# Join and cut mask rows of the edge plan: their width in SBUF and their store to the DRAM table that the attention supertiles read

A Trainium2 kernel in Tile, reviewed for correctness before it was run.

## The reference

~~~python
import numpy as np
import jax
import jax.numpy as jnp
def _softmax(x, axis=-1):
    return jax.nn.softmax(x, axis=axis)
def _gelu(x):
    return jax.nn.gelu(x, approximate=True)
def _silu(x):
    return jax.nn.silu(x)
def _sigmoid(x):
    return jax.nn.sigmoid(x)
def _layernorm(x, axis=-1, eps=1e-05):
    m = jnp.mean(x, axis=axis, keepdims=True)
    v = jnp.var(x, axis=axis, keepdims=True)
    return (x - m) / jnp.sqrt(v + eps)
def _scatter_add(tgt, idx, src, axis=0):
    return tgt.at[idx].add(src)
def _segment_sum(src, seg, n):
    return jax.ops.segment_sum(src, seg, n)
kernel_name = 'mk_gps_d1_gnn_r8_8fad8c'
def setup_inputs(seed: int=0):
    np.random.seed(seed)
    _w = jnp.asarray
    def _rec_inputs():
        import jax
        import jax.numpy as jnp
        _gk = jax.random.key(seed)
        x = -0.0006008 + 1.001 * jax.random.normal(jax.random.fold_in(_gk, 1), (6250, 256), jnp.float32)
        src = jax.random.randint(jax.random.fold_in(_gk, 2), (200000,), 0, 6250, jnp.int32)
        dst = jnp.minimum((6250 * jax.random.uniform(jax.random.fold_in(_gk, 3), (200000,)) ** 2.0).astype(jnp.int32), 49999)
        _o = jnp.argsort(dst, stable=True)
        src = src[_o]
        dst = dst[_o]
        return (x, src, dst)
    x, src, dst = _rec_inputs()
    def _L0_gnn_setup():
        import jax, jax.numpy as jnp
        import numpy as np
        N = 1250
        E = 40000
        IN_DIM = 256
        HID = 256
        HEADS = 4
        NEG_SLOPE = 0.2
        LN_EPS = 1e-05
        def _gat_conv(h, src, dst, W, att_src, att_dst, bias, heads, concat):
            n = h.shape[0]
            d = W.shape[1] // heads
            xh = (h @ W).reshape(n, heads, d)
            a_s = (xh * att_src).sum(-1)
            a_d = (xh * att_dst).sum(-1)
            alpha = jax.nn.leaky_relu(a_s[src] + a_d[dst], NEG_SLOPE)
            amax = jax.ops.segment_max(alpha, dst, num_segments=n)
            e = jnp.exp(alpha - amax[dst])
            z = jax.ops.segment_sum(e, dst, num_segments=n)
            alpha = e / (z[dst] + 1e-16)
            out = jax.ops.segment_sum(xh[src] * alpha[:, :, None], dst, num_segments=n)
            out = out.reshape(n, heads * d) if concat else out.mean(axis=1)
            return out + bias
        def _layernorm(x, g, b):
            mu = x.mean(-1, keepdims=True)
            var = ((x - mu) ** 2).mean(-1, keepdims=True)
            return (x - mu) / jnp.sqrt(var + LN_EPS) * g + b
        key = jax.random.key(seed)
        ks = jax.random.split(key, 24)
        def p(k, shape, fan_in):
            return jax.random.normal(k, shape, jnp.float32) / np.sqrt(fan_in).astype(np.float32)
        dh = HID // HEADS
        inp = {'x': jax.random.normal(ks[0], (N, IN_DIM), jnp.float32), 'edge_index': jax.random.randint(ks[1], (2, E), 0, N, jnp.int32), 'W0': p(ks[2], (IN_DIM, HID), IN_DIM), 'att_src0': p(ks[3], (HEADS, dh), dh), 'att_dst0': p(ks[4], (HEADS, dh), dh), 'bias0': jnp.zeros((HID,), jnp.float32), 'ln_g0': jnp.ones((HID,), jnp.float32), 'ln_b0': jnp.zeros((HID,), jnp.float32), 'W1': p(ks[5], (HID, HID), HID), 'att_src1': p(ks[6], (HEADS, dh), dh), 'att_dst1': p(ks[7], (HEADS, dh), dh), 'bias1': jnp.zeros((HID,), jnp.float32), 'ln_g1': jnp.ones((HID,), jnp.float32), 'ln_b1': jnp.zeros((HID,), jnp.float32), 'W2': p(ks[8], (HID, HID), HID), 'att_src2': p(ks[9], (1, HID), HID), 'att_dst2': p(ks[10], (1, HID), HID), 'bias2': jnp.zeros((HID,), jnp.float32), 'ln_g2': jnp.ones((HID,), jnp.float32), 'ln_b2': jnp.zeros((HID,), jnp.float32)}
        return inp
    _L0_gnn_all = _L0_gnn_setup()
    _L0_gnn_in = {k: v for k, v in _L0_gnn_all.items() if k in ('W0', 'att_src0', 'att_dst0', 'bias0', 'ln_g0', 'ln_b0', 'W1', 'att_src1', 'att_dst1', 'bias1', 'ln_g1', 'ln_b1', 'W2', 'att_src2', 'att_dst2', 'bias2', 'ln_g2', 'ln_b2')}
    del _L0_gnn_all
    def _L0_mix_setup():
        import jax, jax.numpy as jnp
        import numpy as np
        N, F, C, H = (32, 512, 256, 8)
        D = C // H
        EPS_ATTN = 1e-06
        EPS_LN = 1e-05
        def layer_norm(x, g, b):
            mu = jnp.mean(x, axis=-1, keepdims=True)
            var = jnp.var(x, axis=-1, keepdims=True)
            return (x - mu) * jax.lax.rsqrt(var + EPS_LN) * g + b
        key = jax.random.key(seed)
        ks = jax.random.split(key, 8)
        s = 1.0 / np.sqrt(C)
        return {'x': jax.random.normal(ks[0], (N, F, C), jnp.float32), 'Wqkv': jax.random.uniform(ks[1], (3 * C, C), jnp.float32, -s, s), 'ln1_g': jnp.ones((C,), jnp.float32), 'ln1_b': jnp.zeros((C,), jnp.float32), 'W1': jax.random.uniform(ks[2], (C, C), jnp.float32, -s, s), 'b1': jax.random.uniform(ks[3], (C,), jnp.float32, -s, s), 'W2': jax.random.uniform(ks[4], (C, C), jnp.float32, -s, s), 'b2': jax.random.uniform(ks[5], (C,), jnp.float32, -s, s), 'ln2_g': jnp.ones((C,), jnp.float32), 'ln2_b': jnp.zeros((C,), jnp.float32)}
    _L0_mix_all = _L0_mix_setup()
    _L0_mix_in = {k: v for k, v in _L0_mix_all.items() if k in ('Wqkv', 'ln1_g', 'ln1_b', 'W1', 'b1', 'W2', 'b2', 'ln2_g', 'ln2_b')}
    del _L0_mix_all
    def _L0_ffn_setup():
        import jax, jax.numpy as jnp
        import numpy as np
        E = 8
        K = 2
        D = 256
        H = 512
        DOUT = 256
        EPS = 1e-05
        key = jax.random.key(seed)
        ks = jax.random.split(key, 9)
        s = 0.02
        return {'x': jax.random.normal(ks[0], (4, 1024, D), jnp.float32), 'gamma': 1.0 + 0.05 * jax.random.normal(ks[1], (D,), jnp.float32), 'beta': 0.05 * jax.random.normal(ks[2], (D,), jnp.float32), 'Wr': 0.01 * jax.random.normal(ks[3], (D, E), jnp.float32), 'br': jnp.zeros((E,), jnp.float32), 'W1': s * jax.random.normal(ks[4], (E, D, H), jnp.float32), 'b1': s * jax.random.normal(ks[5], (E, H), jnp.float32), 'W2': s * jax.random.normal(ks[6], (E, H, DOUT), jnp.float32), 'b2': s * jax.random.normal(ks[7], (E, DOUT), jnp.float32)}
    _L0_ffn_all = _L0_ffn_setup()
    _L0_ffn_in = {k: v for k, v in _L0_ffn_all.items() if k in ('gamma', 'beta', 'Wr', 'br', 'W1', 'b1', 'W2', 'b2')}
    del _L0_ffn_all
    return {'x': x, 'src': src, 'dst': dst, 'L0_gnn_W0': _L0_gnn_in['W0'], 'L0_gnn_att_src0': _L0_gnn_in['att_src0'], 'L0_gnn_att_dst0': _L0_gnn_in['att_dst0'], 'L0_gnn_bias0': _L0_gnn_in['bias0'], 'L0_gnn_ln_g0': _L0_gnn_in['ln_g0'], 'L0_gnn_ln_b0': _L0_gnn_in['ln_b0'], 'L0_gnn_W1': _L0_gnn_in['W1'], 'L0_gnn_att_src1': _L0_gnn_in['att_src1'], 'L0_gnn_att_dst1': _L0_gnn_in['att_dst1'], 'L0_gnn_bias1': _L0_gnn_in['bias1'], 'L0_gnn_ln_g1': _L0_gnn_in['ln_g1'], 'L0_gnn_ln_b1': _L0_gnn_in['ln_b1'], 'L0_gnn_W2': _L0_gnn_in['W2'], 'L0_gnn_att_src2': _L0_gnn_in['att_src2'], 'L0_gnn_att_dst2': _L0_gnn_in['att_dst2'], 'L0_gnn_bias2': _L0_gnn_in['bias2'], 'L0_gnn_ln_g2': _L0_gnn_in['ln_g2'], 'L0_gnn_ln_b2': _L0_gnn_in['ln_b2'], 'L0_mix_Wqkv': _L0_mix_in['Wqkv'], 'L0_mix_ln1_g': _L0_mix_in['ln1_g'], 'L0_mix_ln1_b': _L0_mix_in['ln1_b'], 'L0_mix_W1': _L0_mix_in['W1'], 'L0_mix_b1': _L0_mix_in['b1'], 'L0_mix_W2': _L0_mix_in['W2'], 'L0_mix_b2': _L0_mix_in['b2'], 'L0_mix_ln2_g': _L0_mix_in['ln2_g'], 'L0_mix_ln2_b': _L0_mix_in['ln2_b'], 'L0_ffn_gamma': _L0_ffn_in['gamma'], 'L0_ffn_beta': _L0_ffn_in['beta'], 'L0_ffn_Wr': _L0_ffn_in['Wr'], 'L0_ffn_br': _L0_ffn_in['br'], 'L0_ffn_W1': _L0_ffn_in['W1'], 'L0_ffn_b1': _L0_ffn_in['b1'], 'L0_ffn_W2': _L0_ffn_in['W2'], 'L0_ffn_b2': _L0_ffn_in['b2']}
def reference(x, src, dst, L0_gnn_W0, L0_gnn_att_src0, L0_gnn_att_dst0, L0_gnn_bias0, L0_gnn_ln_g0, L0_gnn_ln_b0, L0_gnn_W1, L0_gnn_att_src1, L0_gnn_att_dst1, L0_gnn_bias1, L0_gnn_ln_g1, L0_gnn_ln_b1, L0_gnn_W2, L0_gnn_att_src2, L0_gnn_att_dst2, L0_gnn_bias2, L0_gnn_ln_g2, L0_gnn_ln_b2, L0_mix_Wqkv, L0_mix_ln1_g, L0_mix_ln1_b, L0_mix_W1, L0_mix_b1, L0_mix_W2, L0_mix_b2, L0_mix_ln2_g, L0_mix_ln2_b, L0_ffn_gamma, L0_ffn_beta, L0_ffn_Wr, L0_ffn_br, L0_ffn_W1, L0_ffn_b1, L0_ffn_W2, L0_ffn_b2):
    import jax
    import jax.numpy as jnp
    def _L0_gnn_ref(x, edge_index, W0, att_src0, att_dst0, bias0, ln_g0, ln_b0, W1, att_src1, att_dst1, bias1, ln_g1, ln_b1, W2, att_src2, att_dst2, bias2, ln_g2, ln_b2):
        import jax, jax.numpy as jnp
        import numpy as np
        N = 1250
        E = 40000
        IN_DIM = 256
        HID = 256
        HEADS = 4
        NEG_SLOPE = 0.2
        LN_EPS = 1e-05
        def _gat_conv(h, src, dst, W, att_src, att_dst, bias, heads, concat):
            n = h.shape[0]
            d = W.shape[1] // heads
            xh = (h @ W).reshape(n, heads, d)
            a_s = (xh * att_src).sum(-1)
            a_d = (xh * att_dst).sum(-1)
            alpha = jax.nn.leaky_relu(a_s[src] + a_d[dst], NEG_SLOPE)
            amax = jax.ops.segment_max(alpha, dst, num_segments=n)
            e = jnp.exp(alpha - amax[dst])
            z = jax.ops.segment_sum(e, dst, num_segments=n)
            alpha = e / (z[dst] + 1e-16)
            out = jax.ops.segment_sum(xh[src] * alpha[:, :, None], dst, num_segments=n)
            out = out.reshape(n, heads * d) if concat else out.mean(axis=1)
            return out + bias
        def _layernorm(x, g, b):
            mu = x.mean(-1, keepdims=True)
            var = ((x - mu) ** 2).mean(-1, keepdims=True)
            return (x - mu) / jnp.sqrt(var + LN_EPS) * g + b
        n = x.shape[0]
        loop = jnp.arange(n, dtype=edge_index.dtype)
        src = jnp.concatenate([edge_index[0], loop])
        dst = jnp.concatenate([edge_index[1], loop])
        layers = [(W0, att_src0, att_dst0, bias0, ln_g0, ln_b0, HEADS, True), (W1, att_src1, att_dst1, bias1, ln_g1, ln_b1, HEADS, True), (W2, att_src2, att_dst2, bias2, ln_g2, ln_b2, 1, False)]
        h = x
        for i, (W, a_s, a_d, b, g, be, heads, concat) in enumerate(layers):
            h_new = _layernorm(_gat_conv(h, src, dst, W, a_s, a_d, b, heads, concat), g, be)
            if i > 0:
                h_new = h_new + h
            h = jax.nn.relu(h_new)
        return h
    def _L0_mix_ref(x, Wqkv, ln1_g, ln1_b, W1, b1, W2, b2, ln2_g, ln2_b):
        import jax, jax.numpy as jnp
        import numpy as np
        N, F, C, H = (32, 512, 256, 8)
        D = C // H
        EPS_ATTN = 1e-06
        EPS_LN = 1e-05
        def layer_norm(x, g, b):
            mu = jnp.mean(x, axis=-1, keepdims=True)
            var = jnp.var(x, axis=-1, keepdims=True)
            return (x - mu) * jax.lax.rsqrt(var + EPS_LN) * g + b
        n, f, c = x.shape
        qkv = jnp.einsum('nfc,oc->nfo', x, Wqkv)
        q, k, v = jnp.split(qkv, 3, axis=-1)
        q = q.reshape(n, f, H, D)
        k = k.reshape(n, f, H, D)
        v = v.reshape(n, f, H, D)
        q = jax.nn.elu(q) + 1.0
        k = jax.nn.elu(k) + 1.0
        kv = jnp.einsum('nshd,nshm->nhmd', k, v)
        ksum = jnp.sum(k, axis=1)
        z = 1.0 / (jnp.einsum('nlhd,nhd->nlh', q, ksum) + EPS_ATTN)
        t = jnp.einsum('nlhd,nhmd,nlh->nlhm', q, kv, z)
        t = t.reshape(n, f, c)
        x1 = layer_norm(t + x, ln1_g, ln1_b)
        h = jax.nn.gelu(jnp.einsum('nfc,oc->nfo', x1, W1) + b1, approximate=False)
        y = jnp.einsum('nfc,oc->nfo', h, W2) + b2
        return layer_norm(y + x1, ln2_g, ln2_b)
    def _L0_ffn_ref(x, gamma, beta, Wr, br, W1, b1, W2, b2):
        import jax, jax.numpy as jnp
        import numpy as np
        E = 8
        K = 2
        D = 256
        H = 512
        DOUT = 256
        EPS = 1e-05
        mu = jnp.mean(x, axis=-1, keepdims=True)
        var = jnp.mean(jnp.square(x - mu), axis=-1, keepdims=True)
        xn = (x - mu) * jax.lax.rsqrt(var + EPS) * gamma + beta
        logits = jnp.einsum('bsd,de->bse', xn, Wr) + br
        top_vals, top_idx = jax.lax.top_k(logits, K)
        w = jax.nn.softmax(top_vals, axis=-1)
        w_full = jnp.einsum('bsk,bske->bse', w, jax.nn.one_hot(top_idx, E, dtype=w.dtype))
        y = jnp.zeros(x.shape[:-1] + (DOUT,), x.dtype)
        for e in range(E):
            h = jax.nn.gelu(jnp.einsum('bsd,dh->bsh', xn, W1[e]) + b1[e], approximate=False)
            y_e = jnp.einsum('bsh,hd->bsd', h, W2[e]) + b2[e]
            y = y + y_e * w_full[..., e, None]
        return y
    edge_index = jnp.stack([src, dst])
    xn = _layernorm(x, axis=-1)
    x = x + _L0_gnn_ref(xn, edge_index, L0_gnn_W0, L0_gnn_att_src0, L0_gnn_att_dst0, L0_gnn_bias0, L0_gnn_ln_g0, L0_gnn_ln_b0, L0_gnn_W1, L0_gnn_att_src1, L0_gnn_att_dst1, L0_gnn_bias1, L0_gnn_ln_g1, L0_gnn_ln_b1, L0_gnn_W2, L0_gnn_att_src2, L0_gnn_att_dst2, L0_gnn_bias2, L0_gnn_ln_g2, L0_gnn_ln_b2) + _L0_mix_ref(xn[None], L0_mix_Wqkv, L0_mix_ln1_g, L0_mix_ln1_b, L0_mix_W1, L0_mix_b1, L0_mix_W2, L0_mix_b2, L0_mix_ln2_g, L0_mix_ln2_b)[0]
    x = x + _L0_ffn_ref(_layernorm(x, axis=-1)[None], L0_ffn_gamma, L0_ffn_beta, L0_ffn_Wr, L0_ffn_br, L0_ffn_W1, L0_ffn_b1, L0_ffn_W2, L0_ffn_b2)[0]
    return x
_drawn_inputs = setup_inputs
def setup_inputs(seed=0):
    import zlib
    import numpy as np
    out = dict(_drawn_inputs(seed))
    spreads = {'L0_gnn_bias0': (0.0, 0.1),
     'L0_gnn_ln_g0': (1.0, 0.2),
     'L0_gnn_ln_b0': (0.0, 0.1),
     'L0_gnn_bias1': (0.0, 0.1),
     'L0_gnn_ln_g1': (1.0, 0.2),
     'L0_gnn_ln_b1': (0.0, 0.1),
     'L0_gnn_bias2': (0.0, 0.1),
     'L0_gnn_ln_g2': (1.0, 0.2),
     'L0_gnn_ln_b2': (0.0, 0.1),
     'L0_mix_ln1_g': (1.0, 0.2),
     'L0_mix_ln1_b': (0.0, 0.1),
     'L0_mix_ln2_g': (1.0, 0.2),
     'L0_mix_ln2_b': (0.0, 0.1),
     'L0_ffn_br': (0.0, 0.342)}
    factors = {'L0_gnn_att_dst1': 5.868,
     'L0_gnn_att_src2': 3.795,
     'L0_gnn_att_dst2': 8.0,
     'L0_mix_Wqkv': 8.0,
     'L0_mix_b1': 8.0,
     'L0_mix_b2': 3.89,
     'L0_ffn_gamma': 8.0,
     'L0_ffn_beta': 8.0,
     'L0_ffn_Wr': 3.58,
     'L0_ffn_b1': 25.101,
     'L0_ffn_b2': 8.0}
    for name, (base, spread) in spreads.items():
        noise = np.random.default_rng([zlib.crc32(name.encode()), seed]).standard_normal(out[name].shape)
        drawn = base * np.exp(spread * noise) if base else spread * noise
        out[name] = jnp.asarray(drawn.astype(out[name].dtype))
    for name, factor in factors.items():
        out[name] = (out[name] * factor).astype(out[name].dtype)
    return out
~~~

## The kernel before

This version produced NaN or inf:

~~~text
NonfiniteError: joins_106 has 8 nan elements, 2.0202020202020203%
~~~

Parts that the change does not touch are left out, as marked.

~~~python
from contextlib import ExitStack
import concourse.bass as bass
import concourse.tile as tile
from concourse import mybir
from concourse._compat import with_exitstack
F32 = mybir.dt.float32
BF16 = mybir.dt.bfloat16
I32 = mybir.dt.int32
AF = mybir.ActivationFunctionType
OP = mybir.AluOpType
AX = mybir.AxisListType
PS = bass.MemoryType.PSUM
P = 128
N = 6250
NB = 49
NE = 200000
SP = 125
SC = 1600
JB = 13
ROWS = JB * P
SU = 32
NS = 52
NT = NS * SU
SUB = 8
HALF = 16
PAD_DST = 8192
C = 256
HEADS = 4
E = 8
HID = 512
LOW = -1e30
SLOPE = 0.2
LN_EPS = 1e-5
GRP = 4
def counting_sort(tc, pools, consts, key, n_bins, pay, out_rows, tag):
    nc = tc.nc
    sp, psum = pools
    cnt = sp.tile([SP, n_bins], F32, name=f"cnt{tag}")
    junk = sp.tile([SP, SC], F32, name="sort_scan")
# ... lines 40 to 42 left out
    p_tot = psum.tile([SP, P], F32, name="p_sort")
    nc.tensor.matmul(p_tot[:, :n_bins], consts["ones"][:SP, :SP], cnt, start=True, stop=True)
    tot = sp.tile([SP, n_bins], F32, name=f"tot{tag}")
    nc.vector.tensor_copy(tot, p_tot[:, :n_bins])
    end = sp.tile([SP, n_bins], F32, name=f"end{tag}")
    nc.vector.tensor_tensor_scan(end, tot, tot, 0.0, op0=OP.add, op1=OP.max)
    off = sp.tile([SP, n_bins], F32, name=f"off{tag}")
    nc.vector.tensor_sub(off, end, tot)
    p_base = psum.tile([SP, P], F32, name="p_sort")
    nc.tensor.matmul(p_base[:, :n_bins], consts["before"][:SP, :SP], cnt, start=True, stop=True)
    nc.vector.tensor_add(off, off, p_base[:, :n_bins])
    pos = sp.tile([SP, SC], F32, name="sort_pos")
    nc.vector.memset(pos, 0.0)
    for k in range(n_bins):
        mask = sp.tile([SP, SC], F32, name="sort_mask")
        nc.vector.tensor_scalar(mask, key, float(k), None, op0=OP.is_equal)
        run = sp.tile([SP, SC], F32, name="sort_scan")
        nc.vector.tensor_tensor_scan(run, mask, mask, off[:, k:k + 1], op0=OP.add, op1=OP.max)
        nc.vector.copy_predicated(pos, mask.bitcast(I32), run)
    pos_i = sp.tile([SP, SC], I32, name="sort_pos_i")
    nc.vector.tensor_scalar(pos_i, pos, -1.0, None, op0=OP.add)
    group = f"scatter{tag}"
    for c in range(SC):
# ... lines 66 to 68 left out
        if c:
            tc.declare_no_dep(st.ins, group=group, reason="no two edges have one place")
        tc.add_to_no_dep_group(group, st.ins)
def sort_edges(tc, consts, src, dst, rows2, by_lo, by_node, flat):
    nc = tc.nc
    with tc.tile_pool(name="sort", bufs=1) as sp, \
            tc.tile_pool(name="sort_ps", bufs=1, space=PS) as sps:
        pay = sp.tile([SP, SC, 2], I32, name="pay")
        for i, a in enumerate((src, dst)):
            col = sp.tile([SP, SC], I32, name="key_i")
            nc.sync.dma_start(col, a.rearrange("(p e) -> p e", e=SC))
            nc.vector.tensor_copy(pay[:, :, i], col)
        key = sp.tile([SP, SC], F32, name="key")
        for tag, rows in (("_lo", by_lo), ("_hi", by_node)):
            if tag == "_hi":
                pay = sp.tile([SP, SC, 2], I32, name="pay")
                nc.sync.dma_start(pay, by_lo.rearrange("(p c) t -> p c t", p=SP))
            key_i = sp.tile([SP, SC], I32, name="key_i")
# ... lines 87 to 92 left out
        pay = sp.tile([SP, SC, 2], I32, name="pay")
        nc.sync.dma_start(pay, by_node.rearrange("(p c) t -> p c t", p=SP))
        for i in range(2):
            col = sp.tile([SP, SC], I32, name="key_i")
# ... lines 97 to 106 left out
def unordered(tc, tmp, psum, consts, dst):
    nc = tc.nc
    d = tmp.tile([SP, SC + 1], I32, name="ord_d")
# ... lines 110 to 113 left out
    fall = tmp.tile([SP, SC], F32, name="ord_f")
    nc.vector.tensor_tensor(fall, d[:, 1:], d[:, :SC], op=OP.is_lt)
    s = tmp.tile([SP, 1], F32, name="ord_s")
    nc.vector.tensor_reduce(s, fall, axis=AX.X, op=OP.add)
    pt = psum.tile([P, 512], F32, name="ps_a")
    nc.tensor.matmul(pt[:1, :1], s, consts["ones"][:SP, 0:1], start=True, stop=True)
    n = tmp.tile([1, 1], I32, name="ord_n")
    nc.vector.tensor_copy(n, pt[:1, :1])
    return n
def make_consts(tc, cp):
    nc = tc.nc
    consts = {}
    d = cp.tile([P, P], F32, name="d")
# ... lines 127 to 129 left out
    for name, op in (("ident", OP.is_equal), ("before", OP.is_gt)):
        t = cp.tile([P, P], F32, name=name)
        nc.vector.tensor_scalar(t, d, 0.0, None, op0=op)
        consts[name] = t
    ones = cp.tile([P, P], F32, name="ones")
    nc.vector.memset(ones, 1.0)
    lane = cp.tile([P, P], F32, name="lane")
    nc.gpsimd.iota(lane, pattern=[[1, P]], base=0, channel_multiplier=0,
                   allow_small_or_imprecise_dtypes=True)
    pidx = cp.tile([P, 1], F32, name="pidx")
# ... lines 140 to 143 left out
    hrow = cp.tile([HEADS, hs], F32, name="hrow")
    a = cp.tile([HEADS, hs], F32, name="hrow_a")
# ... lines 146 to 149 left out
    hcol = cp.tile([P, HEADS], F32, name="hcol")
    b = cp.tile([P, HEADS], F32, name="hcol_a")
# ... lines 152 to 155 left out
    cmask = cp.tile([P, SU], F32, name="cmask")
# ... lines 157 to 162 left out
def make_plan(tc, kp, tmp, psum, consts, rows2, cut_rows, lane_rows, joins):
# ... lines 164 to 167 left out
    def small(shape, name, dt=F32):
        return tmp.tile(shape, dt, name=name)
# ... lines 170 to 178 left out
                            th[:, :, None].to_broadcast([P, nth, JB]), op=OP.is_lt)
    nbelow = small([P, nth], "nbelow")
    nc.vector.tensor_reduce(nbelow, below, axis=AX.X, op=OP.add)
    pt = psum.tile([P, 512], F32, name="ps_a")
    nc.tensor.matmul(pt[:nth, :1], nbelow, ones[:, 0:1], start=True, stop=True)
    kc = small([nth, 1], "kc")
    nc.vector.tensor_copy(kc, pt[:nth, :1])
    kci = small([nth, 1], "kci", I32)
    nc.vector.tensor_copy(kci, kc)
    table = rows2.rearrange("r s e -> r (s e)")
    drow = small([nth, 2 * P], "drow", I32)
    nc.gpsimd.indirect_dma_start(out=drow, out_offset=None, in_=table,
                                 in_offset=bass.IndirectOffsetOnAxis(ap=kci[:, 0:1], axis=0))
    drf = small([nth, P], "drf")
    nc.vector.tensor_copy(drf, drow[:, P:])
    thp = small([nth, 1], "thp")
    nc.vector.tensor_scalar(thp, pidx[:nth], float(P), None, op0=OP.mult)
    junk = small([nth, P], "junk")
    cnt = small([nth, 1], "cnt")
    nc.vector.tensor_scalar(junk, drf, thp, None, op0=OP.is_lt, op1=OP.add, accum_out=cnt)
    start = small([nth, 1], "start")
    nc.vector.scalar_tensor_tensor(start, kc, float(P), cnt, op0=OP.mult, op1=OP.add)
    nextm = small([P, P], "nextm")
    nc.vector.tensor_scalar(nextm, d, -1.0, None, op0=OP.is_equal)
    pt = psum.tile([P, 512], F32, name="ps_a")
    nc.tensor.matmul(pt[:NB, :1], nextm[:nth, :NB], start, start=True, stop=True)
    stop = small([NB, 1], "stop")
    nc.vector.tensor_copy(stop, pt[:NB, :1])
    kf_i, kl_i = small([NB, 1], "kf_i", I32), small([NB, 1], "kl_i", I32)
    nc.vector.tensor_copy(kf_i, start[:NB])
    nc.vector.tensor_scalar(kf_i, kf_i, 7, None, op0=OP.logical_shift_right)
    nc.vector.tensor_scalar(kl_i, stop, 127.0, None, op0=OP.add)
    nc.vector.tensor_scalar(kl_i, kl_i, 7, None, op0=OP.logical_shift_right)
    kf, nk, some = small([NB, 1], "kf"), small([NB, 1], "nk"), small([NB, 1], "some")
    nc.vector.tensor_copy(kf, kf_i)
    nc.vector.tensor_copy(nk, kl_i)
    nc.vector.tensor_sub(nk, nk, kf)
    nc.vector.tensor_tensor(some, stop, start[:NB], op=OP.is_gt)
    nc.vector.tensor_mul(nk, nk, some)
    odd_i, odd = small([NB, 1], "odd_i", I32), small([NB, 1], "odd")
    nc.vector.tensor_copy(odd_i, nk)
    nc.vector.tensor_scalar(odd_i, odd_i, 1, None, op0=OP.bitwise_and)
    nc.vector.tensor_copy(odd, odd_i)
    nc.vector.tensor_add(nk, nk, odd)
    pt = psum.tile([P, 512], F32, name="ps_a")
    nc.tensor.matmul(pt[:NB, :1], consts["before"][:NB, :NB], nk, start=True, stop=True)
    s0, s1 = small([NB, 1], "s0"), small([NB, 1], "s1")
    nc.vector.tensor_copy(s0, pt[:NB, :1])
    nc.vector.tensor_add(s1, s0, nk)
    ob = small([NB, 2], "ob")
    nc.vector.tensor_sub(ob[:, 0:1], kf, s0)
    nc.vector.tensor_copy(ob[:, 1:2], pidx[:NB])
    it = small([NB, ROWS], "it")
    nc.gpsimd.iota(it, pattern=[[1, ROWS]], base=0, channel_multiplier=0,
                   allow_small_or_imprecise_dtypes=True)
    ge = small([NB, ROWS], "ge")
    nc.vector.tensor_scalar(ge, it, s0, None, op0=OP.is_ge)
    oh = small([NB, ROWS], "oh")
    nc.vector.scalar_tensor_tensor(oh, it, s1, ge, op0=OP.is_lt, op1=OP.mult)
    q["block_hot"] = kp.tile([NB, ROWS], BF16, name="block_hot")
    nc.vector.tensor_copy(q["block_hot"], oh)
    pt = psum.tile([P, 512], F32, name="ps_a")
    for j in range(JB):
        nc.tensor.matmul(pt[:, j * 2:j * 2 + 2], oh[:, j * P:(j + 1) * P], ob, start=True,
                         stop=True)
    kb = small([P, JB, 2], "kb")
    nc.vector.tensor_copy(kb.rearrange("p j t -> p (j t)"), pt[:, :2 * JB])
    tt = small([P, JB], "tt")
    nc.gpsimd.iota(tt, pattern=[[P, JB]], base=0, channel_multiplier=1,
                   allow_small_or_imprecise_dtypes=True)
    kt = small([P, JB], "kt", I32)
    nc.vector.tensor_add(kt, tt, kb[:, :, 0])
    r = small([P, JB, 2 * P], "r", I32)
    for j in range(JB):
        nc.gpsimd.indirect_dma_start(
            out=r[:, j, :], out_offset=None, in_=table,
            in_offset=bass.IndirectOffsetOnAxis(ap=kt[:, j:j + 1], axis=0))
    src, dst = small([P, JB, P], "src_r"), small([P, JB, P], "dst_r")
    nc.vector.tensor_copy(src, r[:, :, :P])
    nc.vector.tensor_copy(dst, r[:, :, P:])
    base = small([P, JB], "base")
    nc.vector.tensor_scalar(base, kb[:, :, 1], float(-P), None, op0=OP.mult)
    lane = small([P, JB, P], "lane_r")
    nc.vector.tensor_tensor(lane, dst, base[:, :, None].to_broadcast([P, JB, P]), op=OP.add)
    lane_b = small([P, JB, P], "lane_b", BF16)
    nc.vector.tensor_copy(lane_b, lane)
    nc.sync.dma_start(lane_rows.rearrange("(j p) e -> p j e", p=P), lane_b)
    q["lane_rows"] = lane_rows
    turn = small([P, JB, P], "turn")
    nc.vector.tensor_tensor(turn[:, :, :P - 1], dst[:, :, 1:], dst[:, :, :P - 1],
                            op=OP.not_equal)
    cut = small([P, JB, P + 1], "cut_r", BF16)
    nc.vector.memset(cut, 0.0)
    nc.vector.tensor_scalar(cut[:, :, 1:P], turn[:, :, :P - 1], LOW, None, op0=OP.mult)
    nc.sync.dma_start(cut_rows.rearrange("(j p) e -> p j e", p=P), cut)
    q["cut_rows"], q["joins"] = cut_rows, joins
    first, last = small([P, JB], "first_d"), small([P, JB], "last_d")
    nc.vector.tensor_copy(first, dst[:, :, 0])
    nc.vector.tensor_copy(last, dst[:, :, P - 1])
    after = small([P, JB], "after")
    nc.vector.memset(after, -1.0)
    nc.vector.tensor_copy(after[:, :JB - 1], first[:, 1:])
    corner = small([P, P], "corner")
    nc.vector.tensor_scalar(corner, d, float(P - 1), None, op0=OP.is_equal)
    pt = psum.tile([P, 512], F32, name="ps_a")
    nc.tensor.matmul(pt[:, :JB], nextm, first, start=True, stop=False)
    nc.tensor.matmul(pt[:, :JB], corner, after, start=False, stop=True)
    goes_on = small([P, JB], "goes_on")
    nc.vector.tensor_tensor(goes_on, last, pt[:, :JB], op=OP.is_equal)
    nc.vector.tensor_scalar(turn[:, :, P - 1], goes_on, -1.0, 1.0, op0=OP.mult, op1=OP.add)
    for name, x, dt in (("src", src, I32), ("lane", lane, BF16), ("turn", turn, BF16)):
        out = kp.tile([P, ROWS], dt, name=f"{name}_c")
        for j0 in range(0, JB, GRP):
            n = min(GRP, JB - j0)
            pt = psum.tile([P, GRP * P], F32, name="ps_t")
            for j in range(n):
                nc.tensor.transpose(pt[:, j * P:(j + 1) * P], x[:, j0 + j, :], consts["ident"])
            nc.scalar.copy(out[:, j0 * P:(j0 + n) * P], pt[:, :n * P])
        q[name] = out
    rows = {}
    for name, x in (("f", first), ("l", last)):
        rep = small([P, JB, HEADS], f"rep_{name}")
        nc.vector.tensor_copy(rep, x[:, :, None].to_broadcast([P, JB, HEADS]))
        out = small([HEADS, ROWS], f"row_{name}")
        for j0 in range(0, JB, GRP):
            n = min(GRP, JB - j0)
            pt = psum.tile([P, GRP * P], F32, name="ps_t")
            for j in range(n):
                nc.tensor.matmul(pt[:HEADS, j * P:(j + 1) * P], rep[:, j0 + j, :],
                                 consts["ident"], start=True, stop=True)
            nc.vector.tensor_copy(out[:, j0 * P:(j0 + n) * P], pt[:HEADS, :n * P])
        rows[name] = out
    b4 = small([NB, HEADS], "b4")
    nc.vector.tensor_copy(b4, pidx[:NB].to_broadcast([NB, HEADS]))
    blk = small([HEADS, ROWS], "row_b")
    w = ROWS // 4
    for i in range(4):
        pt = psum.tile([P, 512], F32, name="ps_a")
        nc.tensor.matmul(pt[:HEADS, :w], b4, oh[:, i * w:(i + 1) * w], start=True, stop=True)
        nc.vector.tensor_copy(blk[:, i * w:(i + 1) * w], pt[:HEADS, :w])
    blk_of = kp.tile([1, NT // 2], I32, name="blk_of")
    nc.vector.tensor_copy(blk_of, blk[0:1, 0:NT:2])
    q["blk_of"] = blk_of
    join = small([HEADS, ROWS + 1], "row_j")
    nc.vector.memset(join, 0.0)
    nc.vector.tensor_tensor(join[:, 1:ROWS], rows["f"][:, 1:], rows["l"][:, :ROWS - 1],
                            op=OP.is_equal)
    one = small([HEADS, ROWS], "row_1")
    nc.vector.tensor_tensor(one, rows["f"], rows["l"], op=OP.is_equal)
    for k, (name, x) in enumerate((("join", None), ("cut_f", join[:, :ROWS]),
                                   ("cut_b", join[:, 1:]))):
        src1 = join
        if x is not None:
            src1 = small([HEADS, ROWS], "row_x")
            nc.vector.tensor_mul(src1, one, x)
        out = small(list(src1.shape), f"{name}_row", BF16)
        nc.vector.tensor_scalar(out, src1, -1.0, -LOW, op0=OP.add, op1=OP.mult)
        nc.sync.dma_start(joins[k:k + 1, :src1.shape[1]], out[0:1])
    st = small([1, 2, NS], "st")
    nc.vector.scalar_tensor_tensor(st[:, 0, :], blk[0:1, 0:NT:SU], float(-P),
                                   rows["f"][0:1, 0:NT:SU], op0=OP.mult, op1=OP.add)
    nc.vector.tensor_copy(st[:, 1, :], join[0:1, 0:NT:SU])
    pt = psum.tile([P, 512], F32, name="ps_a")
    nc.tensor.matmul(pt[:, :2 * NS], ones[0:1, :], st.rearrange("o a s -> o (a s)"), start=True,
                     stop=True)
    jn = small([P, NS], "jn")
    nc.vector.tensor_copy(jn, pt[:, NS:2 * NS])
    star = kp.tile([P, NS], F32, name="star")
    nc.vector.scalar_tensor_tensor(star, pt[:, :NS], pidx, jn, op0=OP.is_equal, op1=OP.mult)
    q["star"] = star
    return q
def leaky(nc, out, x):
    nc.vector.scalar_tensor_tensor(out, x, SLOPE, x, op0=OP.mult, op1=OP.max)
def sum_messages(tc, pools, consts, q, node_rows, adn, h, acc):
    nc = tc.nc
    lp, gp, hp, tp, wk, pmp, exp_, smp = pools
    d1 = C // h + 1
    body = h * d1
    W = body + h
    hs = h * SU
    blk_of, cmask = q["blk_of"], consts["cmask"][:hs]
    hcol, hrow = consts["hcol"][:hs, :h], consts["hrow"][:h, :hs]
    adt = lp.tile([NB, 2 * h, 3, P], BF16, name="adt")
    for k0 in range(0, 2 * h, GRP):
        n = min(GRP, 2 * h - k0)
        pt = pmp.tile([P, GRP, P], F32, name="pm")
        for k in range(n):
            nc.tensor.transpose(pt[:NB, k, :], adn[:, :, k0 + k], consts["ident"])
        for j in range(3):
            nc.vector.tensor_copy(adt[:, k0:k0 + n, j, :], pt[:NB, :n, :])
            if j < 2:
                nc.vector.tensor_tensor(pt[:NB, :n, :], pt[:NB, :n, :],
                                        adt[:, k0:k0 + n, j, :], op=OP.subtract)
    subs = [(i, min(SUB, SU - i)) for i in range(0, SU, SUB)]
    run = lp.tile([HEADS, 1], F32, name="run0")
    nc.vector.memset(run, LOW)
    run = run[:h]
    def gather(s):
        g = []
        for c0, n in subs:
            t = gp.tile([P, SUB, W], F32, name="g")
            for c in range(n):
                i = s * SU + c0 + c
                nc.gpsimd.indirect_dma_start(
                    out=t[:, c, :], out_offset=None, in_=node_rows,
                    in_offset=bass.IndirectOffsetOnAxis(ap=q["src"][:, i:i + 1], axis=0))
            g.append(t)
        return g
    def spread(s):
        i0 = s * SU
        adc = wk.tile([P, 2 * h, 3, SU], BF16, name="adc")
        for k0 in (0, h):
            pt = smp.tile([P, 3 * h, SU], F32, name="sm")
            for k in range(3 * h):
                nc.tensor.matmul(pt[:, k, :], adt[:, k0 + k // 3, k % 3, :],
                                 q["block_hot"][:, i0:i0 + SU], start=True, stop=True)
            nc.scalar.copy(adc[:, k0:k0 + h].rearrange("p k j c -> p (k j) c"), pt)
        ex = exp_.tile([P, 2, 512], F32, name="ex")
        part = [ex[:, j, :HALF * 6 * h].rearrange("p (c k j) -> p c k j", k=2 * h, j=3)
                for j in range(2)]
        hots = []
        for c0, n in subs:
            hot_t = tp.tile([P, SUB, P], BF16, name="hot_t")
            nc.sync.dma_start(hot_t[:, :n], bass.AP(
                tensor=q["lane_rows"].tensor, offset=q["lane_rows"].offset + (i0 + c0) * P,
                ap=[[0, P], [P, n], [1, P]]))
            nc.vector.tensor_scalar(hot_t[:, :n], hot_t[:, :n], consts["pidx"], None,
                                    op0=OP.is_equal)
            for k in range(n):
                c = c0 + k
                nc.tensor.matmul(part[c // HALF][:, c % HALF], hot_t[:, k, :], adc[:, :, :, c],
                                 start=True, stop=True)
            hot = hp.tile([P, SUB, P], F32, name="hot")
            nc.vector.tensor_tensor(
                hot[:, :n], consts["lane"][:, None, :].to_broadcast([P, n, P]),
                q["lane"][:, i0 + c0:i0 + c0 + n, None].to_broadcast([P, n, P]), op=OP.is_equal)
            hots.append(hot)
        exs = wk.tile([P, 2 * h, SU], F32, name="exs")
        for j, c0 in enumerate(range(0, SU, HALF)):
            n = min(HALF, SU - c0)
            nc.vector.tensor_reduce(exs[:, :, c0:c0 + n].rearrange("p k c -> p c k"),
                                    part[j][:, :n], axis=AX.X, op=OP.add)
        return hots, exs, adc
    def weights(s, g, exs, adc, run, before):
        i0 = s * SU
        asc = wk.tile([P, h, SU], F32, name="asc")
        with ExitStack() as behind:
            if before is not None:
                behind.enter_context(tc.issue_after(before))
            for (c0, n), t in zip(subs, g):
                nc.scalar.copy(asc[:, :, c0:c0 + n].rearrange("p h c -> p c h"),
                               t[:, :n, body:])
        amx = wk.tile([P, h, SU], F32, name="amx")
        nc.vector.tensor_tensor(amx, asc, exs[:, :h, :], op=OP.max)
        at = smp.tile([P, P], F32, name="sm")
        nc.tensor.transpose(at[:hs, :], amx.rearrange("p h c -> p (h c)"), consts["ident"])
        cut = wk.tile([P, P + 1], BF16, name="cut")
        nc.sync.dma_start(cut[:hs], bass.AP(
            tensor=q["cut_rows"].tensor, offset=q["cut_rows"].offset + i0 * (P + 1),
            ap=[[0, h], [P + 1, SU], [1, P + 1]]))
        cut = cut[:hs]
        joins = wk.tile([HEADS, 3, SU + 1], BF16, name="joins")
        nc.sync.dma_start(joins[:h], bass.AP(
            tensor=q["joins"].tensor, offset=q["joins"].offset + i0,
            ap=[[0, h], [ROWS + 1, 3], [1, SU + 1]]))
        f = wk.tile([P, P], F32, name="mx_f")
        b = wk.tile([P, P], F32, name="mx_b")
        nc.vector.tensor_tensor_scan(f[:hs], cut[:, :P], at[:hs], LOW, op0=OP.add, op1=OP.max)
        nc.vector.tensor_tensor_scan(b[:hs, ::-1], cut[:, P:0:-1], at[:hs, ::-1], LOW,
                                     op0=OP.add, op1=OP.max)
        ends = wk.tile([P, 2, SU], F32, name="ends")
        nc.vector.tensor_scalar(ends[:hs, 0, :], cmask, f[:hs, P - 1:], None, op0=OP.mult)
        nc.vector.tensor_scalar(ends[:hs, 1, :], cmask, b[:hs, 0:1], None, op0=OP.mult)
        pe = smp.tile([P, 2, SU], F32, name="sm")
        nc.tensor.matmul(pe[:h], hcol, ends[:hs], start=True, stop=True)
        rf = wk.tile([HEADS, SU + 1], F32, name="rf")
        rb = wk.tile([HEADS, SU + 1], F32, name="rb")
        nc.vector.tensor_copy(rf[:h, 0:1], run)
        nc.vector.memset(rb[:h, SU:], LOW)
        nc.vector.tensor_tensor_scan(rf[:h, 1:], joins[:h, 1, :SU], pe[:h, 0, :],
                                     rf[:h, 0:1], op0=OP.add, op1=OP.max)
        nc.vector.tensor_tensor_scan(rb[:h, SU - 1::-1] if SU > 1 else rb[:h, 0:1],
                                     joins[:h, 2, SU - 1::-1], pe[:h, 1, ::-1],
                                     LOW, op0=OP.add, op1=OP.max)
        cf = wk.tile([HEADS, 2, SU], F32, name="cf")
        nc.vector.tensor_tensor(cf[:h, 0, :], rf[:h, :SU], joins[:h, 0, :SU], op=OP.add)
        nc.vector.tensor_tensor(cf[:h, 1, :], rb[:h, 1:], joins[:h, 0, 1:],
                                op=OP.add)
        pc = smp.tile([P, 2, SU], F32, name="sm")
        nc.tensor.matmul(pc[:hs], hrow, cf[:h], start=True, stop=True)
        pick = wk.tile([P, 2, SU], F32, name="pick")
        nc.vector.tensor_tensor(pick[:hs], pc[:hs],
                                cmask[:, None, :].to_broadcast([hs, 2, SU]), op=OP.mult)
        carry = wk.tile([P, 2], F32, name="carry")
        nc.vector.tensor_reduce(carry[:hs], pick[:hs], axis=AX.X, op=OP.add)
        f = wk.tile([P, P], F32, name="mx_f")
        nc.vector.tensor_tensor_scan(f[:hs], cut[:, :P], at[:hs], carry[:hs, 0:1], op0=OP.add,
                                     op1=OP.max)
        m = wk.tile([P, P], F32, name="mx_b")
        nc.vector.tensor_tensor_scan(m[:hs, ::-1], cut[:, P:0:-1], f[:hs, ::-1],
                                     carry[:hs, 1:2], op0=OP.add, op1=OP.max)
        mt = smp.tile([P, h, SU], F32, name="sm")
        nc.tensor.transpose(mt.rearrange("p h c -> p (h c)"), m[:hs, :],
                            consts["ident"][:hs, :hs])
        on = wk.tile([HEADS, 2, HEADS], F32, name="on")
        nc.vector.tensor_scalar(on[:h, 0, :h], consts["ident"][:h, :h], run, None, op0=OP.mult)
        new = wk.tile([P, HEADS], F32, name="new")
        nc.vector.tensor_scalar(new[:hs, :h], hcol, m[:hs, 0:1], None, op0=OP.mult)
        nc.vector.tensor_scalar(new[:hs, :h], new[:hs, :h], cmask[:, 0:1], None, op0=OP.mult)
        po = smp.tile([P, 2, HEADS], F32, name="sm")
        nc.tensor.matmul(po[:, 0, :h], consts["ones"][:h, :], on[:h, 0, :h], start=True,
# ... lines 490 to 492 left out
        dsc = wk.tile([P, h], F32, name="dsc")
        nc.vector.tensor_reduce(dsc, adc[:, h:, :, 0], axis=AX.X, op=OP.add)
        fo = wk.tile([P, 2, h], F32, name="fo")
# ... lines 496 to 498 left out
        fac = wk.tile([P, h], F32, name="fac")
# ... lines 500 to 502 left out
        u = wk.tile([P, 2, h, SU], F32, name="u")
# ... lines 504 to 506 left out
        w = wk.tile([P, h, SU], F32, name="w")
        nc.vector.tensor_sub(w, u[:, 0], u[:, 1])
        nc.scalar.activation(w, w, AF.Exp)
        up = wk.tile([P, h, SU], F32, name="up")
# ... lines 511 to 516 left out
    def add_up(s, g, hots, w, fac):
        i0 = s * SU
        for (c0, n), t, hot in zip(subs, g, hots):
# ... lines 520 to 524 left out
            for k0 in range(0, n, GRP):
# ... lines 526 to 538 left out
                for k in range(0, m, 2):
# ... lines 540 to 544 left out
                    pm = pmp.tile([P, W], F32, name="pm")
# ... lines 546 to 557 left out
def layer_norm(tc, sm, consts, x, n, out=None, keep=None):
    nc = tc.nc
    out = x if out is None else out
    st = sm.tile([P, GRP, 6], F32, name="st")
    mv, rs = keep or (sm.tile([P, GRP, 2], F32, name="mv"), sm.tile([P, GRP], F32, name="rs"))
# ... lines 563 to 572 left out
def transposed(tc, psum, consts, x, n, out):
    nc = tc.nc
    for k in range(2):
        pt = psum.tile([P, GRP * P], F32, name="ps_t")
# ... lines 577 to 580 left out
def project(tc, wk, psum, xt, n, wx, h, node_rows, adn, t0):
# ... lines 582 to 584 left out
    r = wk.tile([P, GRP, body + h], F32, name="r")
    rb = r[:, :, :body].rearrange("p n (h d) -> p n h d", h=h)
    nc.vector.memset(rb[:, :n, :, d:], 1.0)
    for i in range(n):
        pt = psum.tile([P, 512], F32, name="ps_a")
# ... lines 590 to 597 left out
def load_rows(tc, pool, src, t0, n, name):
    nc = tc.nc
    x = pool.tile([P, GRP, C], F32, name=name)
    full = min(n, src.shape[0] // P - t0)
    if full:
        nc.sync.dma_start(x[:, :full], src[t0 * P:(t0 + full) * P, :].rearrange(
            "(n p) c -> p n c", p=P))
    for i in range(full, n):
        left = src.shape[0] - (t0 + i) * P
        nc.vector.memset(x[:, i, :], 0.0)
        nc.sync.dma_start(x[:left, i, :], src[(t0 + i) * P:, :])
    return x
def store_rows(tc, dst, x, t0, n):
    nc = tc.nc
    full = min(n, dst.shape[0] // P - t0)
    if full:
        nc.sync.dma_start(dst[t0 * P:(t0 + full) * P, :].rearrange("(n p) c -> p n c", p=P),
                          x[:, :full])
    for i in range(full, n):
        left = dst.shape[0] - (t0 + i) * P
        nc.sync.dma_start(dst[(t0 + i) * P:, :], x[:left, i, :])
def groups():
    return [(t0, min(GRP, NB - t0)) for t0 in range(0, NB, GRP)]
def across(tc, pool, v, name, width=C):
    t = pool.tile([P, width], F32, name=name)
    tc.nc.sync.dma_start(t, bass.AP(tensor=v.tensor, offset=v.offset, ap=[[0, P], [1, width]]))
    return t
def gat_weights(tc, pool, tmp, psum, w, w_t, att_src, att_dst, h, name):
    nc = tc.nc
    d = C // h
    wx = pool.tile([P, 2, C + 2 * h], F32, name=name)
    nc.sync.dma_start(wx[:, :, :C], w.rearrange("(k p) o -> p k o", p=P))
    wt = tmp.tile([P, 2, C], F32, name="wt")
    nc.sync.dma_start(wt, w_t.rearrange("(k p) o -> p k o", p=P))
    att = tmp.tile([P, 2, 2 * HEADS], F32, name="att_w")
# ... lines 633 to 639 left out
    for k in range(2):
        pt = psum.tile([P, 512], F32, name="ps_a")
# ... lines 642 to 646 left out
def elu1(tc, wk, p, out, name):
    nc = tc.nc
    low = wk.tile(list(p.shape), F32, name=name)
# ... lines 650 to 652 left out
def linear_attention(tc, i, consts, wx0, node_rows0, adn0, res):
    nc = tc.nc
    with tc.tile_pool(name="mix", bufs=1) as mp, \
            tc.tile_pool(name="mix_small", bufs=3) as sm, \
            tc.tile_pool(name="mix_psum", bufs=2, space=PS) as psum:
        xnt = mp.tile([P, 2, NB * P], F32, name="xnt")
        mean = mp.tile([P, NB, 2], F32, name="mean")
        rstd = mp.tile([P, NB], F32, name="rstd")
        wqkv = mp.tile([P, 2, 3 * C], F32, name="wqkv")
        nc.sync.dma_start(wqkv, i["L0_mix_Wqkv_t"].rearrange("(k p) o -> p k o", p=P))
        w1 = mp.tile([P, 2, C], F32, name="w1")
        nc.sync.dma_start(w1, i["L0_mix_W1_t"].rearrange("(k p) o -> p k o", p=P))
        w2 = mp.tile([P, 2, C], F32, name="w2")
        nc.sync.dma_start(w2, i["L0_mix_W2_t"].rearrange("(k p) o -> p k o", p=P))
        b1 = mp.tile([P, 2], F32, name="b1")
# ... lines 668 to 671 left out
        kvm = mp.tile([P, 2, P + 4], F32, name="kvm")
        with tc.tile_pool(name="mix_wk", bufs=2) as wk, \
                tc.tile_pool(name="mix_kv", bufs=1, space=PS) as sps:
            pkv = [sps.tile([P, P + 1], F32, name=f"pkv{j}") for j in range(2)]
            for t0, n in groups():
# ... lines 677 to 682 left out
                for t in range(n):
                    m = min(P, N - (t0 + t) * P)
                    pt = psum.tile([P, 512], F32, name="ps_a")
# ... lines 686 to 688 left out
                    key = wk.tile([P, C], F32, name="key1")
                    elu1(tc, wk, pt[:, :C], key, "low_k")
                    val = wk.tile([P, 2, P + 1], F32, name="val1")
# ... lines 692 to 702 left out
        with tc.tile_pool(name="mix_wk2", bufs=2) as wk, \
                tc.tile_pool(name="mix_ps", bufs=2, space=PS) as mps:
            for t0, n in groups():
                w = n * P
                xt = xnt[:, :, t0 * P:(t0 + n) * P]
                qt = wk.tile([P, 2, GRP * P], F32, name="qt")
                for j in range(2):
                    pt = mps.tile([P, 512], F32, name="ps_q")
# ... lines 711 to 715 left out
                a = wk.tile([P, GRP, C], F32, name="mix_a")
                for t in range(n):
                    pt = mps.tile([P, 2, P + 4], F32, name="ps_n")
# ... lines 719 to 721 left out
                    z = sm.tile([P, 2, 4], F32, name="z")
# ... lines 723 to 729 left out
                    xn = wk.tile([P, C], F32, name="xn")
# ... lines 731 to 737 left out
                at = wk.tile([P, 2, GRP * P], F32, name="mix_at")
                transposed(tc, psum, consts, a, n, at)
                ht = wk.tile([P, 2, GRP * P], F32, name="mix_ht")
                for j in range(2):
                    pt = mps.tile([P, 512], F32, name="ps_q")
# ... lines 743 to 747 left out
                for t in range(n):
                    pt = psum.tile([P, 512], F32, name="ps_a")
# ... lines 750 to 759 left out
def graph_block(ctx, tc, i, out):
    nc = tc.nc
    cp = ctx.enter_context(tc.tile_pool(name="consts", bufs=1))
    dp = ctx.enter_context(tc.tile_pool(name="dram", bufs=1, space=bass.MemoryType.DRAM))
    consts = make_consts(tc, cp)
    eps = cp.tile([P, 1], F32, name="eps")
# ... lines 766 to 769 left out
    for l, h in enumerate(heads):
        node_rows.append(dp.tile([NB * P, C + 2 * h], F32, name=f"node_rows{l}"))
        adn.append(cp.tile([P, NB, 2 * h], F32, name=f"adn{l}"))
        hid.append(dp.tile([NB * P, C], F32, name=f"hid{l}"))
    res = dp.tile([NB * P, C], F32, name="res")
    rows2 = dp.tile([ROWS, 2, P], I32, name="rows2")
    by_lo = dp.tile([NE, 2], I32, name="by_lo")
    by_node = dp.tile([NE, 2], I32, name="by_node")
    flat = [dp.tile([NE], I32, name=f"flat{k}") for k in range(2)]
    cut_rows = dp.tile([ROWS, P + 1], BF16, name="cut_rows")
    lane_rows = dp.tile([ROWS, P], BF16, name="lane_rows")
    joins = dp.tile([3, ROWS + 1], BF16, name="joins")
    with tc.tile_pool(name="ord", bufs=1) as tmp, \
            tc.tile_pool(name="ord_ps", bufs=2, space=PS) as psum:
        fill = tmp.tile([ROWS - NE // P, 2, P], I32, name="fill")
# ... lines 785 to 793 left out
    with tc.tile_pool(name="gat_tmp", bufs=2) as tmp, \
            tc.tile_pool(name="gat_ps", bufs=2, space=PS) as psum:
# ... lines 796 to 799 left out
    kp = kp_ctx.enter_context(tc.tile_pool(name="plan", bufs=1, side="right"))
    with tc.tile_pool(name="plan_tmp", bufs=1) as tmp, \
            tc.tile_pool(name="plan_ps", bufs=2, space=PS) as psum:
        q = make_plan(tc, kp, tmp, psum, consts, rows2, cut_rows, lane_rows, joins)
    linear_attention(tc, i, consts, wx[0], node_rows[0], adn[0], res)
    for l, h in enumerate(heads):
        d = C // h
        body = C + h
        W = body + h
        layer_ctx = ExitStack()
        ap = layer_ctx.enter_context(tc.tile_pool(name="acc", bufs=1))
        acc = ap.tile([P, NB, W], F32, name="acc")
        nc.vector.memset(acc, 0.0)
        with tc.tile_pool(name="lay", bufs=1) as lp, \
                tc.tile_pool(name="rows", bufs=8) as gp, \
                tc.tile_pool(name="hots", bufs=4) as hp, \
                tc.tile_pool(name="hots_t", bufs=3) as tp, \
                tc.tile_pool(name="scores", bufs=2) as wk, \
                tc.tile_pool(name="pm", bufs=4, space=PS) as pmp, \
                tc.tile_pool(name="ex", bufs=1, space=PS) as exp_, \
                tc.tile_pool(name="smp", bufs=2, space=PS) as smp:
            sum_messages(tc, (lp, gp, hp, tp, wk, pmp, exp_, smp), consts, q, node_rows[l],
                         adn[l], h, acc)
        if l == 2:
            kp_ctx.close()
            fw = load_moe(tc, layer_ctx.enter_context(tc.tile_pool(name="moe", bufs=1)), i)
# ... lines 826 to 828 left out
        u = ap.tile([P, 2, NB, h], F32, name="own_u")
# ... lines 830 to 833 left out
        ws = ap.tile([P, NB, h], F32, name="own_w")
        nc.vector.tensor_sub(ws, u[:, 0], u[:, 1])
        nc.scalar.activation(ws, ws, AF.Exp)
        rz = ap.tile([P, NB, h], F32, name="rz")
# ... lines 838 to 841 left out
        with tc.tile_pool(name="nodes", bufs=2) as wk, \
                tc.tile_pool(name="small", bufs=3) as sm, \
                tc.tile_pool(name="psum", bufs=2, space=PS) as psum, \
                tc.tile_pool(name="nodes_ps", bufs=2, space=PS) as nps:
            for t0, n in groups():
                x = wk.tile([P, GRP, W], F32, name="self")
                nc.sync.dma_start(x[:, :n], node_rows[l][t0 * P:(t0 + n) * P, :].rearrange(
                    "(n p) w -> p n w", p=P))
                o = wk.tile([P, GRP, C], F32, name="o")
# ... lines 851 to 866 left out
                if l < 2:
                    store_rows(tc, hid[l], o, t0, n)
                    ot = wk.tile([P, 2, GRP * P], F32, name="ot")
# ... lines 870 to 878 left out
def load_moe(tc, pool, i):
    nc = tc.nc
    f = {}
    f["w1"] = pool.tile([P, E * 2, HID], F32, name="moe_w1")
    nc.sync.dma_start(f["w1"], i["L0_ffn_W1"].rearrange("e (k p) h -> p (e k) h", p=P))
    f["w2"] = pool.tile([P, E * 4, C], F32, name="moe_w2")
    nc.sync.dma_start(f["w2"], i["L0_ffn_W2"].rearrange("e (k p) h -> p (e k) h", p=P))
    f["b1"] = pool.tile([P, E * 4], F32, name="moe_b1")
    nc.sync.dma_start(f["b1"], i["L0_ffn_b1"].rearrange("e (k p) -> p (e k)", p=P))
    f["b2"] = pool.tile([E, C], F32, name="moe_b2")
    nc.sync.dma_start(f["b2"], i["L0_ffn_b2"])
    f["wr"] = pool.tile([P, 2, E], F32, name="moe_wr")
# ... lines 891 to 895 left out
def route(tc, sm, psum, consts, f, xt, t, out):
    nc = tc.nc
    pt = psum.tile([P, 512], F32, name="ps_a")
# ... lines 899 to 901 left out
    lg = sm.tile([P, E], F32, name="lg")
    nc.vector.tensor_add(lg, pt[:, :E], f["br"])
    top = sm.tile([P, 8], F32, name="top")
    nc.vector.max(top, lg)
    at = sm.tile([P, 8], mybir.dt.uint32, name="at")
    nc.vector.max_index(at, top, lg)
    at_f = sm.tile([P, 8], F32, name="at_f")
    nc.vector.tensor_copy(at_f, at)
    p = sm.tile([P, 2], F32, name="p")
# ... lines 911 to 917 left out
    second = sm.tile([P, E], F32, name="second")
    nc.vector.tensor_scalar(second, lane, at_f[:, 1:2], p[:, 1:2], op0=OP.is_equal, op1=OP.mult)
    nc.vector.tensor_add(out, out, second)
def experts(tc, wk, sm, psum, nps, consts, f, y, n):
    nc = tc.nc
    w = n * P
    x = wk.tile([P, GRP, C], F32, name="moe_x")
# ... lines 925 to 928 left out
    xt = wk.tile([P, 2, GRP * P], F32, name="moe_xt")
    transposed(tc, psum, consts, x, n, xt)
    share = wk.tile([P, GRP, E], F32, name="share")
    for t in range(n):
        route(tc, sm, psum, consts, f, xt, t, share[:, t, :])
        pt = psum.tile([P, GRP * P], F32, name="ps_t")
        nc.tensor.transpose(pt[:E, :P], share[:, t, :], consts["ident"])
        st = sm.tile([E, P], F32, name="share_t")
        nc.vector.tensor_copy(st, pt[:E, :P])
        pb = psum.tile([P, 512], F32, name="ps_a")
        nc.tensor.matmul(pb[:, :C], st, f["b2"], start=True, stop=True)
        nc.vector.tensor_add(y[:, t, :], y[:, t, :], pb[:, :C])
    for e in range(E):
        h = wk.tile([P, 4, GRP * P], F32, name="moe_h")
        for j in range(4):
            ph = nps.tile([P, 512], F32, name="ph")
# ... lines 945 to 949 left out
        for t in range(n):
            py = nps.tile([P, C], F32, name="py")
# ... lines 952 to 956 left out
_GNN = [f"L0_gnn_{v}{l}" for l in range(3)
        for v in ("W", "att_src", "att_dst", "bias", "ln_g", "ln_b")]
_MIX = [f"L0_mix_{v}" for v in ("ln1_g", "ln1_b", "b1", "b2", "ln2_g", "ln2_b")]
_FFN = [f"L0_ffn_{v}" for v in ("gamma", "beta", "Wr", "br", "W1", "b1", "W2", "b2")]
_INS = ["x", "src", "dst", *_GNN, *_MIX, *_FFN]
_TRANSPOSED = ["L0_gnn_W0", "L0_gnn_W1", "L0_gnn_W2", "L0_mix_Wqkv", "L0_mix_W1", "L0_mix_W2"]
_OUTS = [((N, C), "float32")]
def kernel(**inputs):
# ... lines 965 to 974 left out
    for name, a in given.items():
        arrays[f"in_{name}_dram"] = a
        args[name] = nc.dram_tensor(f"in_{name}_dram", a.shape, _mybir.dt.from_np(a.dtype),
                                    kind="ExternalInput").ap()
    outs = [nc.dram_tensor(f"out_{n}_dram", shape, _mybir.dt.from_np(_np.dtype(dtype)),
                           kind="ExternalOutput").ap() for n, (shape, dtype) in enumerate(_OUTS)]
    with _tile.TileContext(nc) as tc:
        graph_block(tc, args, *outs)
# ... lines 983 to 985 left out
~~~

## The change

The plan writes three mask rows to the DRAM tile `joins`: whether an edge tile continues the node of the tile before it, and whether a running maximum may pass forwards or backwards through a tile. Each supertile later loads a `[h, 3, SU + 1]` window of that table in one DMA. The change gives the two cut rows the same `ROWS + 1` width as the join row. Their last column is filled with "no join", so one full-row store serves all three rows.

~~~diff
--- before.py
+++ after.py
@@ -328,13 +328,14 @@
     for k, (name, x) in enumerate((("join", None), ("cut_f", join[:, :ROWS]),
                                    ("cut_b", join[:, 1:]))):
         src1 = join
         if x is not None:
-            src1 = small([HEADS, ROWS], "row_x")
-            nc.vector.tensor_mul(src1, one, x)
+            src1 = small([HEADS, ROWS + 1], "row_x")
+            nc.vector.memset(src1[:, ROWS:], 0.0)
+            nc.vector.tensor_mul(src1[:, :ROWS], one, x)
         out = small(list(src1.shape), f"{name}_row", BF16)
         nc.vector.tensor_scalar(out, src1, -1.0, -LOW, op0=OP.add, op1=OP.mult)
-        nc.sync.dma_start(joins[k:k + 1, :src1.shape[1]], out[0:1])
+        nc.sync.dma_start(joins[k:k + 1, :], out[0:1])
     st = small([1, 2, NS], "st")
     nc.vector.scalar_tensor_tensor(st[:, 0, :], blk[0:1, 0:NT:SU], float(-P),
                                    rows["f"][0:1, 0:NT:SU], op0=OP.mult, op1=OP.add)
     nc.vector.tensor_copy(st[:, 1, :], join[0:1, 0:NT:SU])
~~~

## The check

The check is the build for the chip, then a run in the instruction-level simulator with its race detector on. The run must end, and the outputs must be finite and agree with the reference within bounds. The ways it can end:

A. it passes
B. a data race: two accesses to the same memory (SBUF, PSUM or DRAM) that nothing orders, a PSUM bank conflict among them
C. a semaphore race: a wait that different increments can meet, or an increment or clear that is not ordered with a wait and can change what the wait sees
D. deadlock or hang: instructions wait on each other for ever, whether the build finds the cycle, the simulator stops, or the run times out
E. NaN or inf turns up in an output or on the way
F. wrong values: finite, but they differ from the reference by more than the check allows
G. a read of memory that was never written or still holds another tile's data, or an access out of bounds
H. the build refuses the kernel: no space, an operand or instruction that the hardware rules do not allow, or a check of the builder such as low-precision accumulation
I. the chip stops the program with an error

## The review, before the run

**The earlier failure.** `joins` is `[3, ROWS + 1]`, and `weights` reads it with `ap=[[0, h], [ROWS + 1, 3], [1, SU + 1]]` from column `i0 = s * SU`. For s = 51, i0 = 1632, so the window covers columns 1632 to 1664. Column 1664 is `ROWS`, which rows 1 and 2 never received. Two rows times four heads is 8 elements of 4·3·33 = 396, or 2.0202 %. That matches the message exactly and accounts for every NaN in it. Windows with s ≤ 50 end at column 1632 or earlier.

**Coverage after the change.** `src1` is `[HEADS, ROWS + 1]`. `memset(src1[:, ROWS:], 0.0)` fills column 1664 and the multiply fills 0 to 1663. The `tensor_scalar` into `out` therefore reads only written bytes. `joins[k:k + 1, :]` and `out[0:1]` are both `[1, 1665]`, the shape that row 0 already used. All 4995 DRAM elements are written.

**Values.** Column 1664 becomes (0 − 1)·1e30 = −1e30, finite in bf16. No arithmetic consumes it in rows 1 and 2: the scans use `joins[:h, 1, :SU]` and `joins[:h, 2, SU - 1::-1]`, both columns 0 to 31 of the window. Only row 0 uses column `SU`, through `joins[:h, 0, 1:]`, and that row is unchanged.

**Slots and order.** `row_x` has one slot and two tiles, for k = 1 and k = 2. The second tile's first write is now the memset, which waits for the first tile's `tensor_scalar`. All accesses of the first tile come before the second tile's in the code and need nothing of it, so no cycle forms. Each `out` has its own name, so no later `out` takes the slot of an in-flight store. Tile orders the memset and the multiply before the read.

**DRAM ordering.** The three stores go to disjoint rows. Every later access to `joins` is a read through an AP built on the same tensor. That path is unchanged, and the earlier run had reached a last-supertile window through it without a race report.

**Space.** Before padding, the change adds 4 bytes per partition for `row_x` and 2 for each of two bf16 rows. `plan_tmp` holds roughly 120 KB per partition, against about 208 KiB usable by the Trainium skill's SBUF page. PSUM is untouched. In the layer loop the pools take 4 (`pm`) + 2 (`ex`) + 2 (`sm`) = 8 banks, which fits exactly.

**Scans over the tables.** `rf[i+1] = max(rf[i] + cut_f[i], pe_f[i])` and its mirror agree with the definitions of the rows. The sum of two `LOW` values is −2e30, far from overflow. The last supertile holds padding: dst is 8192, so `lane` matches no partition and `star` is 0. The padded tiles add zeros.

**One-head layer.** With h = 1, hs is 32. The window is `[[0,1],[1665,3],[1,33]]`, and the `hcol`, `hrow` and `cmask` slices agree with it.

**Other DRAM tables.** `cut_rows` and `lane_rows` are written over all 13·128 = 1664 rows, and `cut` is memset before columns 1 to 127 are filled. Their last windows end exactly at row 1663. No second short row of this kind appears among them.

**Least trusted place.** The old run stopped at the first four-head last-supertile window, probably in layer 0. The end of that layer, layers 1 and 2, and the expert block may not have run with these tables. The rescale across supertiles (`run`, `new`, `fac`, `star`) is partly left out of view. From the visible lines `run` is the forward maximum of the last segment and `new` is `m` at column 0 of the first tile, which is consistent. A wrong value there is the main remaining risk.

Chances: A 80 %, B 3 %, C 1 %, D 2 %, E 4 %, F 6 %, G 2 %, H 1 %, I 1 %.

Forecast: A

## The result

The version passed the check.

## Why

The evidence decides the main point. The version before stopped on `joins_106 has 8 nan elements, 2.0202020202020203%`; the version after passes, and only these lines differ.

**Size of the hole.** `weights` loads `joins` with `ap=[[0, h], [ROWS + 1, 3], [1, SU + 1]]` from column `i0 = s * SU`. At s = 51, `i0` is 1632, and 33 columns reach column 1664. With h = 4 the window holds 4·3·33 = 396 elements. The old store, `joins[k:k + 1, :src1.shape[1]]`, wrote 1664 columns for the two cut rows, so column 1664 was missing in two rows. The zero step repeats each over four heads: 8 of 396, the reported share. Windows with s ≤ 50 end at column 1632 or earlier.

**Coverage now.** `src1` is 1665 wide, `memset(src1[:, ROWS:], 0.0)` writes its last column and `tensor_mul(src1[:, :ROWS], one, x)` the rest. `out` takes the shape of `src1`, so source and destination of the store are both `[1, 1665]`. All three rows are now stored whole.
- Without the memset, `tensor_scalar` would have read a column that this tile had not written: NaN, or bytes that still belong to an earlier tile.
- With `src1` left unsliced in the multiply, 1665 columns would have met 1664-wide operands.

**Value in the new column.** It is (0 − 1)·1e30 = −1e30, finite. The scans take `joins[:h, 1, :SU]` and `joins[:h, 2, SU - 1::-1]`, so no line shown uses column `SU` of those two rows. As far as the printed code goes, the old NaN was loaded but not needed, and any finite fill would serve. Row 0's column `SU` is used, through `joins[:h, 0, 1:]`. It comes from `join`, which has its own memset and did not change. Its −1e30 plus `LOW` is −2e30, finite.

**Slot and order.** `row_x` has one slot and is used at k = 1 and k = 2. The memset of the second tile waits until the first tile's `tensor_scalar` has read it. All accesses of the first tile come before the second tile's in the code and need nothing of it, so no cycle arises. The three `out` tiles have different names, so none of them takes the slot of another whose store is in flight.

**DRAM store before load.** The loads go through a `bass.AP` built on the tensor of the `joins` tile. The pass, with the race detector on, shows that the stores are ordered before the loads. The lines shown do not show by what mechanism.

**Not settled.** The old run could not show whether later layers and the expert block were right; the pass now covers them for the checked inputs. Which layer's window raised the old message is not printed: eight elements fit h = 4, so layer 0 or 1. Other inputs are not run, and the margin of the output against its bounds is not given. A variant without the memset is not run.

## On a chip

A simulator pass does not show chip timing or chip arithmetic. The Trainium skill's "DMA: Bandwidth & Descriptors" says that a DMA reading what an earlier DMA wrote is ordered only by a wait on the first one's completion semaphore. The `joins` stores and loads depend on such a wait on the chip, and no chip run is shown.

## The review in hindsight

The forecast was right. The deciding step was the factoring of the message: "Two rows times four heads is 8 elements of 4·3·33 = 396, or 2.0202 %." It showed that the missing column explained every NaN that the message counts. The scan slices then showed that the visible scans do not consume the new value.

One step went further than the code allows: "The last supertile holds padding: dst is 8192, so `lane` matches no partition and `star` is 0." The number of used tiles was not counted. 200000 edges fill 1562.5 rows of 128, so 1563 table rows. Each of the 48 block boundaries can share a row, which gives up to 1611 tiles. Rounding each of the 49 blocks up to an even count can add one more each, up to 1660.

That is below 1664, so `NS = 52` is enough. It is also above 1632, so supertile 51 may hold real tiles. The conclusion did not need the padding, because the written table serves real tiles as well.

## What to carry to other kernels

Where a load takes an overlapping window of SU + 1 columns, compute the last window's end and compare it with the columns written in every row of the table, not only in the first. When a tool reports a NaN count, factor it into rows, repeats and columns: if the hole explains the whole count, it is the likely cause of that message, while code after the stop is still unchecked. When a tile is widened, check that the added column is filled before the first instruction that reads the whole tile, and that its value is finite even where nothing uses it, since here the run stopped on a loaded NaN that no visible instruction needed, and right wherever it is used.
